# A change to a kernel

A Trainium2 kernel in raw Bass. Each change is traced through the code before it is run; then its result is given, and at the end why.

## The inputs

From the reference program:

~~~python
kernel_name = 'mk_xattn_ffn_d1_seqx_r4_16de3d'
~~~

The reference program's inputs, by name, type and shape:

~~~text
x: float32 [4, 512, 512]
ctx_2048: float32 [4, 1024, 512]
mask_1xSxS2_ff0: float32 [1, 512, 1024]
L0_xattn_Wq: float32 [512, 2048]
L0_xattn_bq: float32 [2048]
L0_xattn_Wk: float32 [512, 512]
L0_xattn_bk: float32 [512]
L0_xattn_Wv: float32 [512, 512]
L0_xattn_bv: float32 [512]
L0_xattn_Wo: float32 [2048, 512]
L0_xattn_qn_w: float32 [128]
L0_xattn_kn_w: float32 [128]
L0_ffn_w_gate: float32 [2048, 512]
L0_ffn_w_up: float32 [2048, 512]
L0_ffn_w_down: float32 [512, 2048]
~~~

## The kernel

This version passes the check below. Parts that the changes do not touch are left out, as marked.

~~~python
from contextlib import ExitStack
import concourse.bass as bass
from concourse import mybir
F32 = mybir.dt.float32
F32R = mybir.dt.float32r
BF16 = mybir.dt.bfloat16
ALU = mybir.AluOpType
ACT = mybir.ActivationFunctionType
AX_X = mybir.AxisListType.X
P = 128
B, S, D = 4, 512, 512
SE = 1024
NKV, GROUP, HD = 4, 4, 128
F = 2048
DC = D // P
KC = SE // P
# ... lines 17 to 19 left out
SLICE = 512
LN_EPS, RMS_EPS, QUANT_EPS = 1e-5, 1e-6, 1e-5
ROUND = 12582912.0
HI, LO = 0, 1
PASSES = ((HI, HI), (HI, LO), (LO, HI))
POOL_CONSTS, CONSTS = 4, 5
NTILE = B * QT
STAGES = B * NKV
MACROS = STAGES * QT
# ... lines 29 to 54 left out
def attend_state(nc, ctx, sh):
    sh.wq_hl = ctx.enter_context(nc.sbuf_tensor("wq_hl", [P, 2, DC, GW], F32R))
    sh.rowsT = ctx.enter_context(nc.sbuf_tensor("rowsT", [P, 2, DC, S], F32R))
# ... lines 58 to 61 left out
    for name in ("keys_loaded", "wq_loaded", "wq_hi", "wq_split", "ln_stats", "ln_mean", "ln_var", "ln_ready", "ln_done",
# ... lines 63 to 65 left out
        sh.sem[name] = ctx.enter_context(nc.semaphore(name))
def phase_kv(nc, sh, context, w_k, b_k, w_v, b_v, w_gate, w_up, w_down, x, w_q, b_q,
# ... lines 68 to 70 left out
    with ExitStack() as ctx:
# ... lines 72 to 157 left out
        with nc.Block() as block:
            @block.sync
            def _(sp):
# ... lines 161 to 164 left out
                def store(i):
# ... lines 166 to 169 left out
                    sp.dma_start(sh.values[i], f32(v_hl[:, i % 2, :, :, :]).rearrange("p s g d -> p (s g d)")
# ... lines 171 to 220 left out
            def _(pe):
                def turn_rows(i, slot, j, first=False):
# ... lines 223 to 225 left out
                    for c in range(DC):
                        mm = pe.transpose(rowsT_ps[:, c, :], rows[:, slot, c * P:(c + 1) * P], sh.ident[:, :])
                    mm.then_inc(rows_turned, 1)
                def project(i, p, which, out_ps, free, made):
                    if not (isinstance(i, int) and i < 2):
                        pe.wait_ge(free, i - 1)
                    n = 0
                    for c in range(DC):
                        if isinstance(i, int) and i == 0:
                            pe.wait_ge(w_lo, which * DC + c + 1)
                        for a, b in PASSES:
                            mm = pe.matmul(out_ps[p][:, :], ctxT[:, p, a, c, :], w_hl[:, which, b, c, :],
                                           start=(n == 0), stop=(n == 3 * DC - 1))
                            n += 1
                    mm.then_inc(made, 1)
                def turn_keys(i, p):
# ... lines 242 to 244 left out
                    for h in range(NKV):
                        mm = pe.transpose(kT_ps[:, h, :], k_sb[:, p, h, :], sh.ident[:, :])
                    mm.then_inc(k_turned, 1)
                def turn_ff(m, c, half):
# ... lines 249 to 253 left out
                    for i in range(8):
                        at = half * HALF + i * P
                        mm = pe.transpose(tern_ps[:, i, :], tern[:, c % 2, at:at + P], sh.ident_bf[:, :])
                    mm.then_inc(t_turned, 1)
                def turn_x(j):
# ... lines 259 to 261 left out
                    for c in range(DC):
                        mm = pe.transpose(x_ps[:, c, :], x_norm[:, j % 2, c * P:(c + 1) * P], sh.ident[:, :])
                    mm.then_inc(S_["rows_turned"], 1)
                def first_queries():
# ... lines 266 to 268 left out
                    for c in range(DC):
                        for a, b in PASSES:
                            mm = pe.matmul(t_total_ps[:, :], sh.rowsT[:, a, c, 0:P], sh.wq_hl[:, b, c, :],
                                           start=(n == 0), stop=(n == 3 * DC - 1))
                            n += 1
                    mm.then_inc(S_["q_made"], 1)
                def turn_first_queries():
                    pe.wait_ge(S_["q_normed"], 1)
                    for h in range(GROUP):
                        mm = pe.transpose(x_ps[:, h, :], q_sb[:, h, :], sh.ident[:, :])
                    mm.then_inc(S_["q_turned"], 1)
                def step(i, r, g):
# ... lines 281 to 289 left out
                    project(i, p, 0, k_ps, k_biased, k_made)
# ... lines 291 to 300 left out
                    project(i, p, 1, v_ps, v_biased, v_made)
# ... lines 302 to 311 left out
            def _(act):
                def split_hi(w):
                    for c in range(DC):
                        act.wait_ge(w_loaded[w][c], 16)
                        act.activation(w_hl[:, w, HI, c, :], w_raw[:, w, c * SLICE:(c + 1) * SLICE], ACT.Copy
                                       ).then_inc(w_hi, 1)
                def context_hi(i, p):
# ... lines 319 to 321 left out
                    act.activation(ctxT[:, p, HI, :, :], rowsT_ps[:, :, :], ACT.Copy).then_inc(ctx_hi, 1)
                def value_hi(i, p, j):
# ... lines 324 to 326 left out
                    act.activation(v_hl[:, p, HI, :, :], v_sb[:, p, :].rearrange("p (g d) -> p g d", d=HD),
                                   ACT.Copy).then_inc(v_hi, 1)
                def key_hi(i, p, j):
# ... lines 330 to 332 left out
                    act.activation(kT_hl[:, p, HI, :, :], kT_ps[:, :, :], ACT.Copy).then_inc(k_hi, 1)
# ... lines 334 to 346 left out
                def move_ff(m, c, half):
# ... lines 348 to 351 left out
                    act.activation(ternT[:, c % 2, half * HALF:(half + 1) * HALF],
                                   tern_ps[:, :, :].rearrange("p a k -> p (a k)"), ACT.Copy).then_inc(t_moved, 1)
                def x_hi(j):
                    act.wait_ge(S_["rows_turned"], j + 1)
                    act.activation(sh.rowsT[:, HI, :, j * P:(j + 1) * P], x_ps, ACT.Copy
                                   ).then_inc(S_["rows_hi"], 1)
                def wq_hi(chunks):
                    act.wait_ge(S_["wq_loaded"], 16)
                    for c in chunks:
                        act.activation(sh.wq_hl[:, HI, c, :], wq_raw[:, c, :], ACT.Copy
# ... lines 362 to 368 left out
                def query_hi():
                    act.wait_ge(S_["q_turned"], 1)
                    act.activation(sh.qT[:, 0, HI, :, :], x_ps, ACT.Copy, scale=sh.gamma[:, 0:1]
# ... lines 372 to 403 left out
            def _(dve):
                def split_lo(w):
                    for c in range(DC):
                        dve.wait_ge(w_hi, w * DC + c + 1)
                        dve.tensor_tensor(w_hl[:, w, LO, c, :], w_raw[:, w, c * SLICE:(c + 1) * SLICE],
                                          f32(w_hl[:, w, HI, c, :]), ALU.subtract).then_inc(w_lo, 1)
                def context_lo(i, p):
                    dve.wait_ge(ctx_hi, i + 1)
                    dve.tensor_tensor(ctxT[:, p, LO, :, :], rowsT_ps[:, :, :], f32(ctxT[:, p, HI, :, :]),
# ... lines 413 to 418 left out
                def value_lo(i, p):
                    dve.wait_ge(v_hi, i + 1)
                    dve.tensor_tensor(v_hl[:, p, LO, :, :], v_sb[:, p, :].rearrange("p (g d) -> p g d", d=HD),
# ... lines 422 to 434 left out
                def key_lo(i, p):
                    dve.wait_ge(k_hi, i + 1)
                    dve.tensor_tensor(kT_hl[:, p, LO, :, :], kT_ps[:, :, :], f32(kT_hl[:, p, HI, :, :]),
# ... lines 438 to 464 left out
                def x_lo(j):
                    dve.wait_ge(S_["rows_hi"], j + 1)
                    dst = sh.rowsT[:, :, :, j * P:(j + 1) * P]
                    dve.tensor_tensor(dst[:, LO], x_ps, f32(dst[:, HI]), ALU.subtract).then_inc(S_["rows_lo"], 1)
                def wq_lo(chunks):
                    for c in chunks:
                        dve.wait_ge(S_["wq_hi"], c + 1)
                        dve.tensor_tensor(sh.wq_hl[:, LO, c, :], wq_raw[:, c, :], f32(sh.wq_hl[:, HI, c, :]),
# ... lines 473 to 482 left out
                def query_lo():
                    dve.wait_ge(S_["q_hi"], 1)
                    dve.scalar_tensor_tensor(out=sh.qT[:, 0, LO, :, :], in0=x_ps, scalar=sh.gamma[:, 0:1],
# ... lines 486 to 595 left out
def phase_attend(nc, sh, x, mask, w_q, b_q, w_o):
    with ExitStack() as ctx:
# ... lines 598 to 609 left out
        vals = sb("vals", [P, 2, KC, HD], F32R)
# ... lines 611 to 625 left out
        probsT = sb("probsT", [P, 2, 2, KC, 2 * P], F32R)
        oT = sb("oT", [P, 2, GROUP, P], F32R)
        acc = sb("acc", [P, QT, D], F32)
        s_ps = [psum(f"s_ps{i}", [P, SE], F32) for i in range(2)]
        t_ps = [psum(f"t_ps{i}", [P, GROUP, P], F32) for i in range(2)]
        head_ps = psum("head_ps", [P, SLICE], F32)
# ... lines 632 to 650 left out
        pv_made, o_hi, o_lo, o_made, o_added = (sem("pv_made"), sem("o_hi"), sem("o_lo"), sem("o_made"),
# ... lines 652 to 655 left out
        vals_by_tile = sh.values.rearrange("t p (s g d) -> g p s t d", s=2, g=NKV)
# ... lines 657 to 663 left out
        def drive(engine, macro, tail):
# ... lines 665 to 679 left out
            for qt in range(1, QT):
                macro(MACROS - QT + qt, STAGES - 1, NKV - 1, qt, B - 1, final=(qt == QT - 1))
            tail()
        with nc.Block() as block:
            @block.sync
            def _(sp):
# ... lines 686 to 697 left out
                def load_vals(s, b, g):
                    for part in range(2):
                        sp.dma_start(f32(vals[:, part, :, :]),
# ... lines 701 to 725 left out
                for j in range(1, QT):
                    sp.dma_start(mask_sb[:, j, :], mask_rows[j]).then_inc(mask_loaded[j], 16)
                load_wo(0, 0)
                load_vals(0, 0, 0)
                for j in range(QT):
                    load_acc(j, j)
                def body(b, g, ln=False):
                    s = NKV * b + g
                    b1, g1 = (b + 1, 0) if ln else (b, g + 1)
                    slot1 = 0 if ln else (g + 1) % 2
                    if ln:
                        sp.wait_ge(ln_done, QT * (b + 1))
                        for j in range(2):
                            load_rows(QT * (b + 1) + j, j)
                    next_stage(s, b1, g1, slot1)
                    if ln:
                        for j in range(2, QT):
                            sp.wait_ge(ln_done, QT * (b + 1) + j - 1)
                            load_rows(QT * (b + 1) + j, j)
                            if j - 2 == 0:
                                store_acc(b, 0)
                        store_acc(b, 1)
                        store_acc(b, 2)
                    sp.wait_ge(pv_made, 2 * QT * (s + 1))
                    load_vals(s + 1, b1, g1)
                    if ln:
                        store_acc(b, 3)
                        for j in range(QT):
                            sp.wait_ge(acc_stored[j], 16 * b + 16)
                            load_acc(QT * (b + 1) + j, j)
                with sp.Fori(0, B - 1) as b:
                    with sp.Fori(0, NKV - 1) as g:
                        body(b, g)
                    body(b, NKV - 1, ln=True)
                with sp.Fori(0, NKV - 1) as g:
                    body(B - 1, g)
                sp.wait_ge(rows_turned, NTILE)
                for j in range(3):
                    sp.dma_start(sh.rows[:, j, :], sh.x1[j]).then_inc(sh.rows_loaded[j], 16)
                for j in range(QT):
                    store_acc(B - 1, j)
            @block.tensor
            def _(pe):
                def turn_rows(n, j, bank):
                    pe.wait_ge(ln_done, n + 1)
                    for c in range(DC):
                        mm = pe.transpose(bank[:, c, :], rows_n[:, j % 2, c * P:(c + 1) * P],
                                          sh.ident[:, :])
                    mm.then_inc(rows_turned, 1)
                def queries(m, s, qt):
                    pe.wait_ge(wq_split, DC * (s + 1))
                    n = 0
                    for c in range(DC):
                        for a, b_ in PASSES:
                            mm = pe.matmul(row_ps[:, :], rowsT[:, a, c, qt * P:(qt + 1) * P],
                                           wq_hl[:, b_, c, :], start=(n == 0), stop=(n == 3 * DC - 1))
                            n += 1
                    mm.then_inc(q_made, 1)
                def turn_queries(m):
                    pe.wait_ge(q_normed, m + 1)
                    for h in range(GROUP):
                        mm = pe.transpose(head_ps[:, h * P:(h + 1) * P], q_sb[:, h, :], sh.ident[:, :])
                    mm.then_inc(q_turned, 1)
                def scores(k, m, s, slot, qslot, h, key_slot):
                    if not (isinstance(k, int) and k < 2):
                        pe.wait_ge(masked, k - 1)
                    for half in range(2):
                        for n, (a, b_) in enumerate(PASSES):
                            at = (key_slot * 2 + b_) * SE + half * SLICE
                            mm = pe.matmul(s_ps[slot][:, half * SLICE:(half + 1) * SLICE],
                                           qT[:, qslot, a, h, :], keysT[:, bass.ds(at, SLICE)],
                                           start=(n == 0), stop=(n == 2))
                    mm.then_inc(scored, 1)
                def turn_probs(k, ring):
                    pe.wait_ge(normed, k + 1)
                    for half in range(2):
                        if not (isinstance(k, int) and k == 0):
                            pe.wait_ge(p_lo, 2 * k - 2 + half + 1)
                        for i in range(GROUP):
                            c = half * GROUP + i
# ... lines 806 to 824 stand in the diff
                            n += 1
                    mm.then_inc(o_made, 1)
                def macro(m, s, g, qt, b, first=False, final=False, ln=None):
                    k = GROUP * m
                    key_slot = g % 2
                    s1 = s if qt < QT - 1 else s + 1
                    sp_ = s if qt else s - 1
                    for h in range(GROUP):
                        if h == 0:
                            pe.wait_ge(q_lo, m + 1)
                            if qt == 0:
                                pe.wait_ge(keys_loaded, 32 * (s + 1))
                        scores(k + h, m, s, h % 2, qt % 2, h, key_slot)
                        if h == 3 and not final:
                            if not first:
                                pe.wait_ge(o_lo, 2 * m)
                            turn_queries(m + 1)
                        if not (first and h < 2):
                            turn_probs(k + h - 2, (h - 2) % RING)
                        if h == 0 and not final:
                            pe.wait_ge(q_biased, m + 1)
                            if not (isinstance(m, int) and m < 2):
                                pe.wait_ge(o_added, m - 1)
                            queries(m + 1, s1, (qt + 1) % QT)
                        if h == 1 and not first:
                            if qt == 1:
                                pe.wait_ge(vals_loaded, 32 * (sp_ + 1))
                            values(m - 1, sp_, 0)
                        if h == 2:
                            if not first:
                                pe.wait_ge(o_lo, 2 * m - 1)
                                values(m - 1, sp_, 1)
                            if ln is not None:
                                pe.wait_ge(q_biased, m + 2)
                                turn_rows(ln[0], ln[1], rows_in_ps)
                        if h == 3 and not first:
                            if final:
                                pe.wait_ge(o_lo, 2 * m)
                            else:
                                pe.wait_ge(q_biased, m + 2)
                            if ln is not None:
                                pe.wait_ge(rows_lo, ln[0] + 1)
                            project(m - 1, sp_)
                def tail():
                    m = MACROS
# ... lines 870 to 880 stand in the diff
                def row_hi(n, j, bank):
                    act.wait_ge(rows_turned, n + 1)
                    act.activation(rowsT[:, HI, :, j * P:(j + 1) * P], bank[:, :, :], ACT.Copy).then_inc(rows_hi, 1)
                def squares(m):
                    act.wait_ge(q_biased, m + 1)
                    for h in range(GROUP):
                        q = act.activation(junk[:, h, :], q_sb[:, h, :], ACT.Square, accum_out=ssq[:, h:h + 1])
                    q.then_inc(q_squared, 1)
                def query_hi(m, slot):
                    act.wait_ge(q_turned, m + 1)
                    if not (isinstance(m, int) and m < 2):
                        act.wait_ge(scored, GROUP * (m - 1))
                    act.activation(qT[:, slot, HI, :, :], head_ps[:, :].rearrange("p (h k) -> p h k", k=P),
                                   ACT.Copy, scale=sh.gamma[:, 0:1]).then_inc(q_hi, 1)
                def exp(k, ring):
                    act.wait_ge(masked, k + 1)
                    act.activation(probs[:, ring, :], probs[:, ring, :], ACT.Exp, bias=neg_max[:, ring:ring + 1],
                                   scale=-1.0, accum_out=row_sum[:, ring:ring + 1]).then_inc(exped, 1)
                def prob_hi(k, h, prev):
                    for half in range(2):
                        act.wait_ge(p_turned, 2 * k + half + 1)
                        if prev is not None and half == 0:
                            act.wait_ge(pv_made, prev)
# ... lines 904 to 915 stand in the diff
                    for h in range(GROUP):
                        if h == 1 and not final:
                            squares(m + 1)
                        if h == 2 and not first:
                            out_hi(m - 1, 0)
                        if h == 3:
                            if not first:
                                out_hi(m - 1, 1)
                            if ln is not None:
                                row_hi(ln[0], ln[1], rows_in_ps)
                            if not final:
                                query_hi(m + 1, (qt + 1) % 2)
                        if not (first and h < 2):
                            prev = None
                            if h == 2 and not first:
                                prev = 2 * (m - 1) + 1
                            if h == 0 and not (isinstance(m, int) and m < 2):
                                prev = 2 * (m - 2) + 2
                            prob_hi(k + h - 2, (h - 2) % GROUP, prev)
                        exp(k + h, h)
                def tail():
                    m = MACROS
# ... lines 938 to 944 stand in the diff
                def row_stats(n, j, x_rows, loaded, loads):
                    dve.wait_ge(loaded, loads)
                    dve.bn_stats(stats[:, j % 2, :], x_rows).then_inc(ln_stats, 1)
                    value = held(dve, n + 1)
                    dve.wait_ge(sh.const_done, CONSTS)
                    dve.wait_ge(ln_stats, value)
                    dve.bn_aggr(mean_var[:, j % 2, :], stats[:, j % 2, :]).then_inc(ln_mean, 1)
                def row_norm(n, j, x_rows):
                    dve.wait_ge(ln_ready, n + 1)
                    if not (isinstance(n, int) and n < 2):
                        dve.wait_ge(rows_turned, n - 1)
                    dve.tensor_scalar(rows_n[:, j % 2, :], x_rows, mean_var[:, j % 2, 0:1],
                                      ln_rstd[:, j % 2:j % 2 + 1], ALU.subtract, ALU.mult).then_inc(ln_done, 1)
                def row_lo(n, j, bank):
                    dve.wait_ge(rows_hi, n + 1)
                    dst = rowsT[:, :, :, j * P:(j + 1) * P]
                    dve.tensor_tensor(dst[:, LO], bank[:, :, :], f32(dst[:, HI]), ALU.subtract).then_inc(rows_lo, 1)
                def query_bias(m, g):
                    dve.wait_ge(q_made, m + 1)
                    if not (isinstance(m, int) and m == 0):
                        dve.wait_ge(q_turned, m)
                    dve.tensor_tensor(q_sb[:, :, :].rearrange("p h d -> p (h d)"), row_ps[:, :],
                                      bq[:, bass.ds(g, 1), :].rearrange("p a n -> p (a n)"), ALU.add
                                      ).then_inc(q_biased, 1)
                def query_norm(m):
                    dve.wait_ge(q_ready, m + 1)
                    dve.tensor_tensor(q_sb[:, :, :], q_sb[:, :, :],
                                      q_rstd[:, :].unsqueeze(2).broadcast_to([P, GROUP, HD]), ALU.mult
                                      ).then_inc(q_normed, 1)
                def query_lo(m, slot):
                    dve.wait_ge(q_hi, m + 1)
                    dve.scalar_tensor_tensor(out=qT[:, slot, LO, :, :].rearrange("p h k -> p (h k)"),
                                             in0=head_ps[:, :], scalar=sh.gamma[:, 0:1],
                                             in1=f32(qT[:, slot, HI, :, :]).rearrange("p h k -> p (h k)"),
                                             op0=ALU.mult, op1=ALU.subtract).then_inc(q_lo, 1)
                def add_mask(k, ring, qt, slot):
                    made, turned = held(dve, k + 1), held(dve, 2 * (k - RING) + 2)
                    dve.wait_ge(mask_loaded[qt], 16)
                    dve.wait_ge(scored, made)
                    if not (isinstance(k, int) and k < RING):
                        dve.wait_ge(p_turned, turned)
                    dve.tensor_tensor_reduce(probs[:, ring, :], s_ps[slot][:, :], mask_sb[:, qt, :], -1.0,
                                             3.4e38, ALU.add, ALU.min, neg_max[:, ring:ring + 1]
                                             ).then_inc(masked, 1)
                def invert(k, ring):
                    dve.wait_ge(exped, k + 1)
                    dve.reciprocal(row_inv[:, ring:ring + 1], row_sum[:, ring:ring + 1]).then_inc(inverted, 1)
                def prob_lo(k, h):
                    for half in range(2):
                        dve.wait_ge(p_hi, 2 * k + half + 1)
# ... lines 995 to 1004 stand in the diff
                    dve.wait_ge(acc_loaded[qt], 16 * b + 16)
                    dve.tensor_tensor(acc[:, qt, :], row_ps[:, :], acc[:, qt, :], ALU.add).then_inc(o_added, 1)
                def macro(m, s, g, qt, b, first=False, final=False, ln=None):
                    k = GROUP * m
                    if qt < QT - 1:
                        g1 = g
                    else:
                        g1 = 0 if ln is not None else g + 1
                    for h in range(GROUP):
                        if h == 0 and ln is not None:
                            row_stats(ln[0], ln[1], rows[:, ln[1] % 2, :], rows_loaded[ln[1] % 2],
                                      16 * (QT // 2 * (ln[2] - 1) + ln[1] // 2 + 1))
                        if h == 1:
                            if first:
                                dve.wait_ge(bq_loaded, 16)
                            if not final:
                                query_bias(m + 1, g1)
                            if ln is not None:
                                row_norm(ln[0], ln[1], rows[:, ln[1] % 2, :])
                        if h == 2:
                            if not final:
                                query_norm(m + 1)
                            if not first:
                                out_lo(m - 1, 0)
                        if h == 3 and not first:
                            out_lo(m - 1, 1)
                        if h == 3 and ln is not None:
                            row_lo(ln[0], ln[1], rows_in_ps)
                        add_mask(k + h, h, qt, h % 2)
                        if h == 3 and not final:
                            query_lo(m + 1, (qt + 1) % 2)
                        if not (first and h < 2):
                            prob_lo(k + h - 2, (h - 2) % GROUP)
                        invert(k + h, h)
                    if not first:
                        add_out(m - 1, b, (qt - 1) % QT)
                def tail():
                    m = MACROS
# ... lines 1043 to 1049 stand in the diff
            @block.gpsimd
            def _(pool):
                def row_rstd(n, j):
                    value = held(pool, n + 1)
                    pool.wait_ge(sh.const_done, CONSTS)
                    pool.wait_ge(ln_mean, value)
                    pool.tensor_scalar(var_eps[:, j % 2:j % 2 + 1], mean_var[:, j % 2, 1:2], 1.0, LN_EPS,
                                       ALU.mult, ALU.add).then_inc(ln_var, 1)
                    pool.wait_ge(ln_var, n + 1)
                    pool.tensor_tensor(ln_rstd[:, j % 2:j % 2 + 1], var_eps[:, j % 2:j % 2 + 1],
                                       sh.minus_half[:, 0:1], ALU.pow).then_inc(ln_ready, 1)
                def query_rstd(m):
                    value = held(pool, m + 1)
                    pool.wait_ge(sh.const_done, CONSTS)
                    pool.wait_ge(q_squared, value)
                    pool.tensor_scalar(msq[:, :], ssq[:, :], 1.0 / HD, RMS_EPS, ALU.mult, ALU.add
                                       ).then_inc(q_mean, 1)
                    pool.wait_ge(q_mean, m + 1)
                    pool.tensor_tensor(q_rstd[:, :], msq[:, :], sh.minus_half[:, :], ALU.pow).then_inc(q_ready, 1)
                def normalise(k, ring):
                    value = held(pool, k + 1)
                    pool.wait_ge(sh.const_done, CONSTS)
                    pool.wait_ge(inverted, value)
                    pool.tensor_scalar(probs[:, ring, :], probs[:, ring, :], row_inv[:, ring:ring + 1], 1.0,
                                       ALU.mult, ALU.mult).then_inc(normed, 1)
                def split_wq(s, c, last_use):
                    if c == 0:
                        loads, uses = held(pool, 16 * (s + 1)), held(pool, 0 if last_use is None else last_use)
                        pool.wait_ge(sh.const_done, CONSTS)
                        pool.wait_ge(wq_loaded, loads)
                        if last_use is not None:
                            pool.wait_ge(q_made, uses)
                    pool.tensor_scalar(wq_hl[:, HI, c, :], wq_raw[:, c, :], 1.0, 1.0, ALU.mult, ALU.mult
                                       ).then_inc(wq_hi, 1)
                    pool.wait_ge(wq_hi, DC * s + c + 1)
                    pool.tensor_tensor(wq_hl[:, LO, c, :], wq_raw[:, c, :], f32(wq_hl[:, HI, c, :]),
                                       ALU.subtract).then_inc(wq_split, 1)
                def split_wo(s, h, last_use):
                    if h == 0:
                        loads, uses = held(pool, 16 * (s + 1)), held(pool, 0 if last_use is None else last_use)
                        pool.wait_ge(sh.const_done, CONSTS)
                        pool.wait_ge(wo_loaded, loads)
                        if last_use is not None:
                            pool.wait_ge(o_made, uses)
                    pool.tensor_scalar(wo_hl[:, HI, h, :], wo_raw[:, h, :], 1.0, 1.0, ALU.mult, ALU.mult
                                       ).then_inc(wo_hi, 1)
                    pool.wait_ge(wo_hi, GROUP * s + h + 1)
                    pool.tensor_tensor(wo_hl[:, LO, h, :], wo_raw[:, h, :], f32(wo_hl[:, HI, h, :]),
                                       ALU.subtract).then_inc(wo_split, 1)
                def macro(m, s, g, qt, b, first=False, final=False, ln=None):
                    k = GROUP * m
                    last_stage = isinstance(s, int) and s == STAGES - 1
                    for h in range(GROUP):
                        if h == 0 and ln is not None:
                            row_rstd(ln[0], ln[1])
                        if h == 1 and not final:
                            query_rstd(m + 1)
                        normalise(k + h, h)
                        if not last_stage:
                            for c in {(2, 1): (0, 1), (2, 2): (2, 3)}.get((qt, h), ()):
                                split_wq(s + 1, c, QT * (s + 1))
                        if qt == 1 and h < 3:
                            for c in {0: (0, 1), 1: (2,), 2: (3,)}[h]:
                                split_wo(s, c, None if isinstance(s, int) and s == 0 else QT * s)
                drive(pool, macro, lambda: None)
def phase_ffn(nc, sh, out):
    with ExitStack() as ctx:
        def sb(name, shape, dt):
            return ctx.enter_context(nc.sbuf_tensor(name, shape, dt))
        def psum(name, shape, dt):
            return ctx.enter_context(nc.psum_tensor(name, shape, dt))
        def sem(name):
            return ctx.enter_context(nc.semaphore(name))
        RING = 4
        FS = F // SLICE
        w_gu = sb("f_w_gu", [P, 2, FS, SLICE // P, DC, P], BF16)
        w_dn = sb("f_w_dn", [P, DC, FC, P], BF16)
        rows = sh.rows
        stats = sb("f_stats", [P, RING, 6], F32)
        mean_var = sb("f_mean_var", [P, RING, 2], F32)
# ... lines 1130 to 1176 left out
        with nc.Block() as block:
# ... lines 1178 to 1209 left out
            def _(pe):
                def turn_x(n, p):
# ... lines 1212 to 1214 left out
                    for c in range(DC):
                        mm = pe.transpose(xT_ps[:, c, :], xq[:, p % 2, c * P:(c + 1) * P], sh.ident_bf[:, :])
                    mm.then_inc(x_turned, 1)
                def gate_up(n, p, f):
# ... lines 1219 to 1224 left out
                    for w, ps in ((0, g_ps), (1, u_ps)):
                        for c in range(DC):
                            mm = pe.matmul(ps[f % 2][:, :], xqT[:, p % 2, c, :], w_gu[:, w, f, :, c, :],
                                           start=(c == 0), stop=(c == DC - 1))
                    mm.then_inc(made, 1)
                def turn_hidden(n, p):
                    pe.wait_ge(hrounded, n + 1)
                    for half in range(2):
                        if not (isinstance(n, int) and n == 0):
                            pe.wait_ge(h_moved, 2 * n - 2 + half + 1)
                        for i in range(8):
                            c = 8 * half + i
                            mm = pe.transpose(hT_ps[half][:, i, :], hid_q[:, p % 2, c * P:(c + 1) * P],
                                              sh.ident_bf[:, :])
                        mm.then_inc(h_turned, 1)
                def down_product(n, chunks):
# ... lines 1241 to 1244 left out
                    for c in chunks:
                        if c % 8 == 0:
                            pe.wait_ge(h_moved, 2 * n + c // 8 + 1)
                        mm = pe.matmul(y_ps[:, :], hid_qT[:, c, :], w_dn[:, :, c, :], start=(c == 0),
                                       stop=(c == FC - 1))
                    if FC - 1 in chunks:
                        mm.then_inc(down, 1)
# ... lines 1252 to 1268 left out
            def _(act):
# ... lines 1270 to 1273 left out
                def x_move(n, p):
# ... lines 1275 to 1277 left out
                    act.activation(xqT[:, p % 2, :, :], xT_ps[:, :, :], ACT.Copy).then_inc(x_moved, 1)
# ... lines 1279 to 1290 left out
                def h_move(n, half):
# ... lines 1292 to 1294 left out
                    act.activation(hid_qT[:, 8 * half:8 * half + 8, :], hT_ps[half][:, :, :], ACT.Copy
# ... lines 1296 to 1473 left out
def build(nc, x, ctx_2048, mask, w_q, b_q, w_k, b_k, w_v, b_v, w_o, qn_w, kn_w, w_gate, w_up, w_down, out):
    sh = Shared()
    sh.keys = nc.dram_tensor("keys_scratch", (B * KC, P, 2 * NKV * P), F32, kind="Internal").ap()
    sh.values = nc.dram_tensor("values_scratch", (B * KC, P, 2 * NKV * HD), F32, kind="Internal").ap()
# ... lines 1478 to 1509 left out
~~~

## The check

Each version is built for the chip and then run in the instruction-level simulator with its race detector on. The run must end, and the outputs must be finite and agree with the reference within bounds. A version can fail by a data race, a semaphore race, a deadlock, NaN or inf, wrong values, a read of memory that it has not written, or a refusal by the build. The simulator fills memory that was never written with NaN and refuses most reads of bytes that still belong to an earlier tile. The race detector takes semaphore waits and drains, with what follows from them, as order. Queue order serves between TensorE's matmuls and transposes, except in the row-tile case below; on another engine it does not order a compute instruction's write after an earlier compute instruction's read, whatever the distance. It also counts as data races, when nothing orders them, two engines on one PSUM bank and 32-partition quadrant, reads included; two matmuls from different row tiles of one tiling mode into one bank and quadrant; and two Pool instructions in which different Q7 cores both read or both write the same 16 partitions, the cores being counted from each operand's start partition. A wait on an engine's compute instruction covers its earlier compute instructions. Most reads of SBUF or PSUM bytes last written under another tensor's name are refused, padding included.

## Change 1, to the kernel above

~~~diff
--- before.py
+++ after.py
@@ -806,19 +806,21 @@
                             mm = pe.transpose(t_ps[half][:, i, :], probs[:, ring, c * P:(c + 1) * P],
                                               sh.ident[:, :])
                         mm.then_inc(p_turned, 1)
-                def values(m, s, pair):
+                def values(m, s, pair, bank=head_ps):
                     pe.wait_ge(p_lo, 2 * (GROUP * m + 2 * pair) + 4)
                     n = 0
                     for c in range(KC):
                         for a, b_ in PASSES:
-                            mm = pe.matmul(head_ps[:, 0:2 * P], vals[:, a, c, :], probsT[:, pair, b_, c, :],
+                            mm = pe.matmul(bank[:, 0:2 * P], vals[:, a, c, :], probsT[:, pair, b_, c, :],
                                            start=(n == 0), stop=(n == 3 * KC - 1))
                             n += 1
                     mm.then_inc(pv_made, 1)
-                def project(m, s):
+                def project(m, s, final=False):
                     pe.wait_ge(wo_split, GROUP * (s + 1))
                     n = 0
                     for h in range(GROUP):
+                        if final and h % 2 == 0:
+                            pe.wait_ge(o_lo, 2 * m + h // 2 + 1)
                         for a, b_ in PASSES:
                             mm = pe.matmul(row_ps[:, :], oT[:, a, h, :], wo_hl[:, b_, h, :], start=(n == 0),
                                            stop=(n == 3 * GROUP - 1))
@@ -870,11 +872,9 @@
                     turn_probs(UNITS - 2, 2)
                     turn_probs(UNITS - 1, 3)
                     values(m - 1, STAGES - 1, 0)
-                    pe.wait_ge(o_lo, 2 * m - 1)
-                    values(m - 1, STAGES - 1, 1)
-                    pe.wait_ge(o_lo, 2 * m)
+                    values(m - 1, STAGES - 1, 1, bank=s_ps[0])
                     pe.wait_ge(o_added, m - 1)
-                    project(m - 1, STAGES - 1)
+                    project(m - 1, STAGES - 1, final=True)
                 drive(pe, macro, tail)
             @block.scalar
             def _(act):
@@ -904,12 +904,12 @@
                         act.activation(probsT[:, h // 2, HI, half * GROUP:(half + 1) * GROUP,
                                               (h % 2) * P:(h % 2 + 1) * P], t_ps[half][:, :, :], ACT.Copy
                                        ).then_inc(p_hi, 1)
-                def out_hi(m, pair):
+                def out_hi(m, pair, bank=head_ps):
                     act.wait_ge(pv_made, 2 * m + pair + 1)
                     if not (isinstance(m, int) and m == 0):
                         act.wait_ge(o_made, m)
                     act.activation(oT[:, HI, 2 * pair:2 * pair + 2, :],
-                                   head_ps[:, 0:2 * P].rearrange("p (h k) -> p h k", k=P), ACT.Copy
+                                   bank[:, 0:2 * P].rearrange("p (h k) -> p h k", k=P), ACT.Copy
                                    ).then_inc(o_hi, 1)
                 def macro(m, s, g, qt, b, first=False, final=False, ln=None):
                     k = GROUP * m
@@ -938,7 +938,7 @@
                     prob_hi(UNITS - 2, 2, 2 * (m - 2) + 2)
                     prob_hi(UNITS - 1, 3, None)
                     out_hi(m - 1, 0)
-                    out_hi(m - 1, 1)
+                    out_hi(m - 1, 1, bank=s_ps[0])
                 drive(act, macro, tail)
             @block.vector
             def _(dve):
@@ -995,10 +995,10 @@
                         dst = probsT[:, h // 2, :, half * GROUP:(half + 1) * GROUP, (h % 2) * P:(h % 2 + 1) * P]
                         dve.tensor_tensor(dst[:, LO], t_ps[half][:, :, :], f32(dst[:, HI]), ALU.subtract
                                           ).then_inc(p_lo, 1)
-                def out_lo(m, pair):
+                def out_lo(m, pair, bank=head_ps):
                     dve.wait_ge(o_hi, 2 * m + pair + 1)
                     dst = oT[:, :, 2 * pair:2 * pair + 2, :]
-                    dve.tensor_tensor(dst[:, LO], head_ps[:, 0:2 * P].rearrange("p (h k) -> p h k", k=P),
+                    dve.tensor_tensor(dst[:, LO], bank[:, 0:2 * P].rearrange("p (h k) -> p h k", k=P),
                                       f32(dst[:, HI]), ALU.subtract).then_inc(o_lo, 1)
                 def add_out(m, b, qt):
                     dve.wait_ge(o_made, m + 1)
@@ -1043,7 +1043,7 @@
                     prob_lo(UNITS - 2, 2)
                     prob_lo(UNITS - 1, 3)
                     out_lo(m - 1, 0)
-                    out_lo(m - 1, 1)
+                    out_lo(m - 1, 1, bank=s_ps[0])
                     add_out(m - 1, B - 1, QT - 1)
                 wait_stores(dve)
                 drive(dve, macro, tail)
~~~

### Trace

1. Hunks in diff order.
 - PE `values` gains `bank=head_ps`. Its output becomes `bank[:, 0:2 * P]`, 256 fp32 columns, 1 KiB per partition.
 - PE `project` gains `final`, with waits on `o_lo` at heads 0 and 2. It touches `oT`, `wo_hl` and `row_ps`.
 - PE `tail` drops `wait_ge(o_lo, 2 * m - 1)` and `wait_ge(o_lo, 2 * m)`, sends pair 1 to `s_ps[0]`, and calls `project(..., final=True)`.
 - ACT `out_hi` gains `bank`; the ACT tail reads `s_ps[0]` for pair 1.
 - DVE `out_lo` gains `bank`; the DVE tail reads `s_ps[0]` for pair 1.

2. Numbers. `STAGES = 4 * 4 = 16`. The definition of `QT` is in a left-out line, but `S = 512` and `P = 128` fit four row tiles. `MACROS` is then 64, and with four units per macro `UNITS` is 256. The last macro is m=63 (units 252 to 255) and the tail has `m = 64`. The formulas below also hold symbolically.

3. New parameters. Each default `bank=head_ps` is evaluated after `head_ps` has been created. The calls in `macro` pass no bank and no `final`, so macros 0 to 63 emit exactly the old instructions. Only the tail changes.

4. Legality of the new output. `s_ps[0]` is `[P, SE]` fp32, 4 KiB per partition, so two banks. Columns 0:256 lie within its first bank. The matmul writes fp32 to PSUM with N=256, below 512. ACT and DVE may read PSUM. `out_lo` has one PSUM input and one SBUF input, within the Trainium skill's PSUM page limit of one PSUM tensor input per VectorE instruction. The name `s_ps[0]` is used by both writer and readers, and the written range 0:256 equals the range read.

5. Is `s_ps[0]` free when pair 1 is written? Its last scores are unit 254 (h=2, `h % 2` = 0); unit 255 uses `s_ps[1]`. The reader is DVE `add_mask(254)`, which increments `masked`. PE never waits explicitly for `masked` 255. However, `values(63, 15, 1)` begins with `pe.wait_ge(p_lo, 2 * (GROUP * m + 2 * pair) + 4)`, which is 2*(252+2)+4 = 512. The 512th `p_lo` comes from `prob_lo(255)` half 1 in the DVE tail, well after `add_mask(254)` on that queue, and a wait on an engine's compute instruction covers its earlier compute instructions. The bank is drained; ACT's `exp` reads `probs`, not `s_ps`.

6. Can another matmul disturb the bits of that bank? Scores matmuls on `s_ps[0]` all precede on PE, and MATMULs complete in program order by the skill's TensorE page. The first new matmul has `start=True`, clearing the whole bank; the remaining 23 accumulate and nothing else targets the bank meanwhile. The old scores there are not needed again.

7. Removed wait `o_lo >= 127`. It kept pair 1 from overwriting pair 0 in `head_ps` before `out_hi(63, 0)` and `out_lo(63, 0)` had read it. Pair 1 now goes elsewhere, so PE does not write `head_ps` after `values(63, 15, 0)`. Does pair 0 still find `head_ps` free? In macro 63, h=3 with `final`, `pe.wait_ge(o_lo, 2 * m)` is 126, which is `out_lo(62, 1)`, itself behind `out_hi(62, 1)` through `o_hi`. No `turn_queries` runs in the final macro. That wait remains.

8. Bank sharing across engines in the tail. PE may write `s_ps[0]` while ACT or DVE reads `head_ps`: separate PSUM tensors, separate banks. ACT `out_hi(63, 1)` may read `s_ps[0]` while DVE `out_lo(63, 0)` reads `head_ps`: again different banks. On `s_ps[0]` itself, ACT reads after `pv_made >= 128`, and DVE reads after `o_hi >= 128`, so PE, ACT and DVE follow one another. For `head_ps`, the order is `pv_made` 127, then `o_hi` 127.

9. Removed wait `o_lo >= 128` before `project`. Inside, m=63: h=0 waits `2 * 63 + 0 + 1` = 127, and h=2 waits `2 * 63 + 1 + 1` = 128. Heads 0 and 1 of `oT` HI and LO come from pair 0, finished at `o_lo` 127, with HI covered by `out_lo(63, 0)` having waited on `o_hi` 127. Heads 2 and 3 come from pair 1 and are covered by 128. Each slice is read after its writer.

10. Does early projection collide with pair 1's writes? ACT writes `oT[:, HI, 2:4]` and DVE writes `oT[:, LO, 2:4]` while PE may read heads 0:2. Per partition each HI or LO plane has heads of 512 bytes, so 0:2 and 2:4 are disjoint. Overwriting the older `oT` contents is held by `act.wait_ge(o_made, m)` with 63, after `project(62)`; DVE follows through `o_hi`.

11. `row_ps`. `pe.wait_ge(o_added, m - 1)` is 63, so `add_out(62)` has read the bank. The group then stays open across the wait at h=2, but no PE instruction to `row_ps` comes between, and `add_out(63)` waits `o_made >= 64`, incremented by the group's last matmul. So pausing in mid-group leaves the sum intact.

12. Semaphore counts. `pv_made` still gets two increments from the tail, 127 then 128, both from PE in order; ACT's wait for 127 may see 128, and both increments come after the producing matmuls. SP's last use is at s=14, `2 * QT * 15` = 120. `o_hi`, `o_lo` and `o_made` keep their totals of 128, 128 and 64, one engine each.

13. Could the tail stall? PE `turn_probs(254)` and `(255)` need `normed` and `p_lo` up to 510. ACT `prob_hi(254)` needs `pv_made` 126, made in macro 63 by `values(62, …, 1)`. `prob_hi(255)` needs `p_turned` 512, issued before any `values` of the tail. DVE reaches `prob_lo(254)` after `add_out(62)`, which needs `o_made` 63 from macro 63's `project`. Then pair 0 and pair 1 run, `out_hi` and `out_lo` run for both, and `project` finds 127 and then 128. None of these awaits something queued behind itself.

14. Weighing. The riskiest new access is the pair 1 matmul into `s_ps[0]` against `add_mask(254)`; the `p_lo` 512 wait in `values` closes it. The split `o_lo` waits match the halves of `oT`. The arithmetic and operands are unchanged apart from the bank. The forecast is that this version will pass.

Verdict before the run: it passes the check (chance of passing: 95 in 100).

### Result

The version passed the check.

## Why change 1 passed

A near version failed with a data race:

~~~text
PsumBankConflict: PSUM bank conflict (core 0): Activation READ(head_ps) and the earlier PE WRITE(head_ps) both use PSUM bank 6, partitions 0-31, and nothing orders them: the earlier instruction is PE instruction #1390 and engine Activation is only synchronized with PE instructions through #1371.
Prior Instruction I-3374 :  PE Matmult out=[dt.float32@head_ps_set+256:[[512, 128], [1, 256]]] in=[dt.float32r@probsT_set+6400:[[8192, 128], [1, 256]], dt.float32r@vals_set+128:[[2048, 128], [1, 128]]] start_tensor_calc=False stop_tensor_calc=False tile_size=(128, 128) tile_position=(0, 0) 
[cut]
~~~

From that version to this one:

~~~diff
--- before.py
+++ after.py
@@ -807,10 +807,10 @@
                                               sh.ident[:, :])
                         mm.then_inc(p_turned, 1)
-                def values(m, s, pair):
+                def values(m, s, pair, bank=head_ps):
                     pe.wait_ge(p_lo, 2 * (GROUP * m + 2 * pair) + 4)
                     n = 0
                     for c in range(KC):
                         for a, b_ in PASSES:
-                            mm = pe.matmul(head_ps[:, pair * 2 * P:(pair + 1) * 2 * P], vals[:, a, c, :], probsT[:, pair, b_, c, :],
+                            mm = pe.matmul(bank[:, 0:2 * P], vals[:, a, c, :], probsT[:, pair, b_, c, :],
                                            start=(n == 0), stop=(n == 3 * KC - 1))
                             n += 1
@@ -855,4 +855,5 @@
                         if h == 2:
                             if not first:
+                                pe.wait_ge(o_lo, 2 * m - 1)
                                 values(m - 1, sp_, 1)
                             if ln is not None:
@@ -872,5 +873,5 @@
                     turn_probs(UNITS - 1, 3)
                     values(m - 1, STAGES - 1, 0)
-                    values(m - 1, STAGES - 1, 1)
+                    values(m - 1, STAGES - 1, 1, bank=s_ps[0])
                     pe.wait_ge(o_added, m - 1)
                     project(m - 1, STAGES - 1, final=True)
@@ -904,10 +905,10 @@
                                               (h % 2) * P:(h % 2 + 1) * P], t_ps[half][:, :, :], ACT.Copy
                                        ).then_inc(p_hi, 1)
-                def out_hi(m, pair):
+                def out_hi(m, pair, bank=head_ps):
                     act.wait_ge(pv_made, 2 * m + pair + 1)
                     if not (isinstance(m, int) and m == 0):
                         act.wait_ge(o_made, m)
                     act.activation(oT[:, HI, 2 * pair:2 * pair + 2, :],
-                                   head_ps[:, pair * 2 * P:(pair + 1) * 2 * P].rearrange("p (h k) -> p h k", k=P), ACT.Copy
+                                   bank[:, 0:2 * P].rearrange("p (h k) -> p h k", k=P), ACT.Copy
                                    ).then_inc(o_hi, 1)
                 def macro(m, s, g, qt, b, first=False, final=False, ln=None):
@@ -938,5 +939,5 @@
                     prob_hi(UNITS - 1, 3, None)
                     out_hi(m - 1, 0)
-                    out_hi(m - 1, 1)
+                    out_hi(m - 1, 1, bank=s_ps[0])
                 drive(act, macro, tail)
             @block.vector
@@ -995,8 +996,8 @@
                         dve.tensor_tensor(dst[:, LO], t_ps[half][:, :, :], f32(dst[:, HI]), ALU.subtract
                                           ).then_inc(p_lo, 1)
-                def out_lo(m, pair):
+                def out_lo(m, pair, bank=head_ps):
                     dve.wait_ge(o_hi, 2 * m + pair + 1)
                     dst = oT[:, :, 2 * pair:2 * pair + 2, :]
-                    dve.tensor_tensor(dst[:, LO], head_ps[:, pair * 2 * P:(pair + 1) * 2 * P].rearrange("p (h k) -> p h k", k=P),
+                    dve.tensor_tensor(dst[:, LO], bank[:, 0:2 * P].rearrange("p (h k) -> p h k", k=P),
                                       f32(dst[:, HI]), ALU.subtract).then_inc(o_lo, 1)
                 def add_out(m, b, qt):
@@ -1043,5 +1044,5 @@
                     prob_lo(UNITS - 1, 3)
                     out_lo(m - 1, 0)
-                    out_lo(m - 1, 1)
+                    out_lo(m - 1, 1, bank=s_ps[0])
                     add_out(m - 1, B - 1, QT - 1)
                 wait_stores(dve)
~~~

The easiest place to break was pair 1's product in the tail. Change 1 removes `pe.wait_ge(o_lo, 2 * m - 1)`, which had kept PE off `head_ps` until pair 0 was read. What replaces it is a different bank: `values(m - 1, STAGES - 1, 1, bank=s_ps[0])`, with `out_hi` and `out_lo` reading the same place. That bank is free because `values` first waits `p_lo` up to 512, which comes from `prob_lo(UNITS - 1, 3)`, queued on DVE after the last `add_mask` that reads `s_ps[0]`.

The near version dropped the `o_lo` wait in both `macro` and tail but kept pair 1 in `head_ps`, at columns `pair * 2 * P`. Its message shows the PE write at `head_ps_set+256`, pair 1's half, against an Activation read of `head_ps`, both in bank 6, with Activation synchronized only through #1371 and the write at #1390. The reader is likely `out_hi` of pair 0, which waits for pair 0's `pv_made` and an earlier `o_made`, not for pair 1's product. The deciding rule is in the check's terms and the PSUM skill page: two engines on one bank and quadrant conflict even at disjoint columns. This version restores the wait in `macro` and uses another bank in the tail.

On a chip. No chip run of this version is shown, and a pass in the simulator leaves that open.

The trace in hindsight. The forecast was right. Steps 5, 7 and 8 decided it: `p_lo` 512 frees `s_ps[0]`, and pair 0's readers stay in `head_ps`, a separate bank. Recounted with four row tiles: 2*(252+2)+4 = 512, `o_lo` 127 and 128, `pv_made` 127 and 128, SP's last wait 2*4*15 = 120; all agree.

Step 2 took `QT` from a left-out line, inferred as four; `GROUP * m + h` units and the loops agree with it. Step 8's separate banks rest on unseen allocation, though two 4 KiB `s_ps`, two `t_ps` and `head_ps` at bank 6 fit the message. The pass settles, in the simulator only, the open `row_ps` group of step 11 and the stall check of step 13.

To carry over. When a wait between a PSUM bank's readers and the next matmul is removed and nothing else orders them, check that the matmul goes to another bank or quadrant, since disjoint columns of one bank and quadrant still conflict, and find the wait that shows the last reader there is done.
